# A change to a kernel

A Trainium2 kernel in raw Bass. Each change is traced through the code before it is run; then its result is given, and at the end why.

## The inputs

From the reference program:

~~~python
kernel_name = 'mk_flamingo_gated_d2_seqx_r8_cc55f9'
~~~

The reference program's inputs, by name, type and shape:

~~~text
x: float32 [16, 128, 128]
ctx_1024: float32 [16, 128, 128]
mask_BxS2_bf0: bool [16, 128]
g_xattn: float32 [2]
g_ffn: float32 [2]
L0_xattn_Wq: float32 [128, 128]
L0_xattn_bq: float32 [128]
L0_xattn_Wk: float32 [128, 128]
L0_xattn_bk: float32 [128]
L0_xattn_Wv: float32 [128, 128]
L0_xattn_bv: float32 [128]
L0_xattn_Wo: float32 [128, 128]
L0_xattn_bo: float32 [128]
L0_ffn_shared_up: float32 [1, 128, 512]
L0_ffn_shared_down: float32 [1, 512, 128]
L0_ffn_routed_up: float32 [8, 128, 512]
L0_ffn_routed_down: float32 [8, 512, 128]
L0_ffn_router_w: float32 [128, 8]
L1_xattn_Wq: float32 [128, 1024]
L1_xattn_Wk: float32 [128, 1024]
L1_xattn_Wv: float32 [128, 1024]
L1_xattn_Wo: float32 [1024, 128]
L1_xattn_bo: float32 [128]
L1_ffn_gate_w: float32 [8, 128]
L1_ffn_gate_b: float32 [8]
L1_ffn_w1: float32 [8, 512, 128]
L1_ffn_b1: float32 [8, 512]
L1_ffn_w2: float32 [8, 128, 512]
L1_ffn_b2: float32 [8, 128]
~~~

## The kernel

This version passes the check below. Parts that the changes do not touch are left out, as marked.

~~~python
from contextlib import ExitStack
import numpy as np
import concourse.bass as bass
from concourse import mybir
F32 = mybir.dt.float32
BF16 = mybir.dt.bfloat16
U8 = mybir.dt.uint8
I32 = mybir.dt.int32
ALU = mybir.AluOpType
ACT = mybir.ActivationFunctionType
AX = mybir.AxisListType.X
B, S, D = 16, 128, 128
HEADS = 16
DK = D // HEADS
DH = 64
INNER = HEADS * DH
F = 512
FC = F // 128
E = 8
# ... lines 20 to 25 stand in the diff
R = 8
ROWS = (D + 2, 2 * D + 1)
NTILES = [(uses * B * S + E * 127) // 128 for uses in (2, 1)]
EPS = 1e-5
FMAX = float(np.finfo(np.float32).max)
class Tools:
    def __init__(self, nc, ctx, tag, used):
        self.nc, self.ctx, self.tag, self.used = nc, ctx, tag, used
    def sb(self, name, shape, dt=F32):
        return self.ctx.enter_context(self.nc.sbuf_tensor(f"{self.tag}_{name}", shape, dt))
    def ps(self, name, shape, dt=F32):
        return self.ctx.enter_context(self.nc.psum_tensor(f"{self.tag}_{name}", shape, dt))
    def sem(self, name):
        self.used.append(self.nc.alloc_semaphore(f"{self.tag}_{name}"))
        return self.used[-1]
# ... lines 41 to 44 left out
def start_phase(nc, k, w):
    with ExitStack() as ctx:
# ... lines 47 to 52 left out
        def _(sp):
            sp.dma_start(k.x[:, :, :], w["xr"]).then_inc(x_loaded, 16)
            sp.dma_start(k.graw[:, 0:2], w["g_xattn"].partition_broadcast(128)).then_inc(loaded, 16)
            sp.dma_start(k.graw[:, 2:4], w["g_ffn"].partition_broadcast(128)).then_inc(loaded, 16)
            sp.dma_start(k.ident[:, :], w["ident"]).then_inc(loaded, 16)
            for dst, src in [(k.wq0[:, :], w["wq0"]), (k.wk0[:, :], w["wk0"]), (k.wv0[:, :], w["wv0"]), (k.bqkv0[:, :], w["bqkv0"]),
                             (k.headmask[:, :], w["headmask"]), (k.wo0[:, :, :], w["wo0"]),
                             (k.bo0[:, :], w["bo0"].partition_broadcast(128))]:
                sp.dma_start(dst, src).then_inc(k.att0_in, 16)
# ... lines 62 to 67 left out
        def _(dve):
            nc.vector.memset(k.half[:, :], -0.5)
            dve.wait_ge(x_loaded, 16)
            with dve.Fori(0, GROUPS) as g:
                for s in range(GB):
                    nc.vector.bn_stats(k.stats[:, GB * g + s, :], k.x[:, GB * g + s, :])
def norm_stats(nc, dve, k, own, ready):
    m0, m1 = k.stats[:, :, 1], k.stats[:, :, 4]
    v0, v1 = k.stats[:, :, 2], k.stats[:, :, 5]
    nc.vector.tensor_tensor(k.mean[:, :], m0, m1, ALU.add).then_inc(own, 1)
    nc.vector.tensor_tensor(k.diff[:, :], m0, m1, ALU.subtract).then_inc(own, 1)
    nc.vector.tensor_tensor(k.var[:, :], v0, v1, ALU.add).then_inc(own, 1)
# ... lines 80 to 86 left out
def invert_std(nc, k, ready):
    for g in range(GROUPS):
        own = slice(GB * g, GB * g + GB)
        nc.gpsimd.tensor_tensor(k.rstd[:, own], k.var[:, own], k.half[:, own], ALU.pow).then_inc(ready, 1)
def attention_phase(nc, k, w, layer):
    first = layer == 0
    scale = float(np.float32(1.0) / np.sqrt(np.float32(DK if first else DH)))
    earlier = list(k.used)
    OC = 1 if first else HEADS * DH // 128
    gate = 2 * 0 + layer
    with ExitStack() as ctx:
        t = Tools(nc, ctx, f"att{layer}", k.used)
        if first:
            wo, bo, wq, wk, wv, bqkv, headmask = k.wo0, k.bo0, k.wq0, k.wk0, k.wv0, k.bqkv0, k.headmask
            bq = t.sb("bq", [128, 1])
            bv = t.sb("bv", [128, S])
        else:
            wo, bo, wv, wqk, causal, hidden = k.wo1, k.bo1, k.wv1, k.wqk, k.causal, k.hidden
        ctxT = [t.sb(f"ctxT{i}", [128, S]) for i in range(2)]
        xn = [t.sb(f"xn{i}", [128, D]) for i in range(2)]
        xnT = [t.sb(f"xnT{i}", [128, S]) for i in range(2)]
        if first:
            qT = [t.sb(f"qT{i}", [128, U, S]) for i in range(2)]
            kraw = [t.sb(f"kraw{i}", [128, S]) for i in range(2)]
            kT = [t.sb(f"kT{i}", [128, G, S]) for i in range(2)]
            v = [t.sb(f"v{i}", [128, G, U, G, DK]) for i in range(2)]
        else:
            qT = [t.sb(f"qT{i}", [128, HEADS, S]) for i in range(2)]
            v = [t.sb(f"v{i}", [128, INNER]) for i in range(2)]
            bias = [t.sb(f"bias{i}", [128, S]) for i in range(2)]
        oT = [t.sb(f"oT{i}", [128, OC, S]) for i in range(2)]
        probs = [t.sb(f"probs{i}", [128, G, S]) for i in range(2 * U)]
# ... lines 119 to 121 left out
        pT = [t.sb(f"pT{i}", [128, G, S]) for i in range(2)]
        sc_ps = [t.ps(f"sc_ps{i}", [128, G, S]) for i in range(4 if first else 2)]
        t_ps = [t.ps(f"t_ps{i}", [128, G, S]) for i in range(1 if first else 2)]
        SB, TB = len(sc_ps), len(t_ps)
        q_ps = t.ps("q_ps", [128, G, S])
        kv_ps = q_ps if first else t.ps("kv_ps", [128, G, S])
        o_ps = t.ps("o_ps", [128, G, S])
        y_ps = t.ps("y_ps", [128, G, S])
        weights = k.att0_in if first else k.att1_in
        ctx_in = [t.sem(f"ctx_in{i}") for i in range(2)]
# ... lines 132 to 137 left out
        q_made, q_ready = t.sem("q_made"), t.sem("q_ready")
        v_made, v_ready = t.sem("v_made"), t.sem("v_ready")
# ... lines 140 to 153 left out
        spread = [q_ps, kv_ps, o_ps, y_ps]
        QE = 1 if first else U
        VE = 1 if first else 2
        def batch(i, par, ahead=0):
            return 2 * i + par + ahead, (par + ahead) % 2
# ... lines 159 to 161 left out
        def _(sp):
            experts = [(k.wup[:, :, :], w[f"up{layer}"]), (k.wdn[:, :, :, :], w[f"down{layer}"])]
            biases = [] if first else [(k.b1[:, :, :], w["b1"]), (k.b2[:, :, :], w["b2"].partition_broadcast(128))]
            for par in range(2):
                sp.dma_start(ctxT[par][:, :], w["ctxT"][par]).then_inc(ctx_in[par], 16)
            for dst, src in experts:
                sp.dma_start(dst, src).then_inc(k.w_in[layer], 16)
            sp.dma_start(k.slots[layer].bitcast(I32), w[f"padding{layer}"]).then_inc(k.slots_set, 16)
            for dst, src in biases:
                sp.dma_start(dst, src).then_inc(k.bias_in, 16)
            with sp.Fori(1, PAIRS) as i:
                for par in range(2):
                    b, _p = batch(i, par)
                    if first:
                        sp.wait_ge(v_made, b - 1)
                    else:
                        sp.wait_ge(sc_made, U * (b - 1))
                    sp.dma_start(ctxT[par][:, :], w["ctxT"][b]).then_inc(ctx_in[par], 16)
        NW = 7 if first else 5
        @block.tensor
        def _(pe):
            def x_transpose(i, par, ahead):
                b, q = batch(i, par, ahead)
                pe.wait_ge(xn_ready, b + 1)
                if first and not (isinstance(b, int) and b == 0):
                    pe.wait_ge(q_ready, b)
                    pe.wait_ge(v_ready, 1 if isinstance(b, int) and b == 1 else b - 1)
                elif not first:
                    pe.wait_ge(q_ready, QE * b)
                nc.tensor.transpose(q_ps[:, 0, :], xn[q][:, :], k.ident[:, :]).then_inc(xnT_made, 1)
            def project_q(i, par, ahead, g):
                b, q = batch(i, par, ahead)
# ... lines 194 to 198 left out
                if g or not (isinstance(b, int) and b == 0):
                    pe.wait_ge(q_ready, QE * b + g)
                for hh in range(G):
                    mm = nc.tensor.matmul(q_ps[:, hh, :], wqk[:, G * g + hh, :], xnT[q][:, :], start=True, stop=True)
                mm.then_inc(q_made, 1)
            def project_k(i, par, ahead):
                b, q = batch(i, par, ahead)
                pe.wait_ge(ctx_in[q], 16 * (turns(i, par, ahead) + 1))
                pe.wait_ge(xnT_ready, b + 1)
                nc.tensor.matmul(kv_ps[:, 0, :], wk[:, :], ctxT[q][:, :], start=True, stop=True).then_inc(k_made, 1)
            def project_v(i, par, ahead, half):
                b, q = batch(i, par, ahead)
                if first:
                    if isinstance(b, int):
                        pe.wait_ge(q_ready, min(b + 2, B) if b else 1)
                    else:
                        pe.wait_ge(q_ready, b + 2)
# ... lines 216 to 223 stand in the diff
                b, q = batch(i, par, ahead)
                if first:
                    pe.wait_ge(q_ready, b + 1)
                    pe.wait_ge(k_ready, b + 1)
                else:
                    pe.wait_ge(q_ready, QE * b + g + 1)
                    pe.wait_ge(ctx_in[q], 16 * (turns(i, par, ahead) + 1))
                if g >= SB or not (isinstance(b, int) and b == 0):
                    pe.wait_ge(exp_done if first else masked, U * b + g - SB + 1)
                if first:
                    nc.tensor.matmul(sc_ps[g % SB][:, :, :].rearrange("p a b -> p (a b)"), qT[q][:, g, :],
                                     kT[q][:, :, :].rearrange("p a b -> p (a b)"), start=True, stop=True).then_inc(sc_made, 1)
                    return
                for hh in range(G):
                    mm = nc.tensor.matmul(sc_ps[g % SB][:, hh, :], qT[q][:, G * g + hh, :], ctxT[q][:, :],
                                          start=True, stop=True)
                mm.then_inc(sc_made, 1)
            def turn_probs(i, par, g):
                b, q = batch(i, par)
                pe.wait_ge(probs_ready, U * b + g + 1)
                if g >= TB or not (isinstance(b, int) and b == 0):
                    pe.wait_ge(pT_ready, U * b + g - TB + 1)
                for hh in range(G):
                    mm = nc.tensor.transpose(t_ps[g % TB][:, hh, :], probs[U * q + g][:, hh, :], k.ident[:, :])
                mm.then_inc(pT_made, 1)
# ... lines 249 to 255 stand in the diff
                    for hh in range(G):
                        mm = nc.tensor.matmul(o_ps[32 * g:32 * g + 32, 0, :],
                                              v[q][:, hh, g, :, :].rearrange("p a b -> p (a b)"),
                                              pT[g % 2][:, hh, :], start=(hh == 0), stop=(hh == G - 1))
                else:
                    if g or not (isinstance(b, int) and b == 0):
                        pe.wait_ge(o_ready, U * b + g)
# ... lines 263 to 269 stand in the diff
                b, q = batch(i, par, ahead)
                pe.wait_ge(o_ready, (b + 1) if first else U * (b + 1))
                if not (isinstance(b, int) and b == 0):
                    pe.wait_ge(x_ready, b)
                elif first:
                    pe.wait_ge(bo_full, 1)
                for c in range(OC):
                    mm = nc.tensor.matmul(y_ps[:, 0, :], oT[q][:, c, :], wo[:, c, :], start=(c == 0), stop=(c == OC - 1))
                mm.then_inc(y_made, 1)
            def pair(i, is_first, is_last):
# ... lines 280 to 285 stand in the diff
                            values(i, par, 0, g - 1)
                        elif has_before:
                            values(i, par, -1, U - 1)
                        if g == 0 and not is_last:
# ... lines 290 to 298 stand in the diff
                                if g == 1:
                                    project_k(i, par, 2)
                                if g == 2:
                                    project_q(i, par, 2, 0)
                            else:
                                if g:
                                    project_q(i, par, 2, g - 1)
                                if g == 3:
                                    project_q(i, par, 2, 3)
                        if g < U - 1:
                            if has_next:
                                scores(i, par, 1, g + 1)
                        elif not is_last:
                            scores(i, par, 2, 0)
            pe.wait_ge(weights, 16 * NW)
            if first:
# ... lines 315 to 320 left out
                    project_q(0, par, 0, 0)
                    if par == 0:
                        project_v(0, par, 0, 0)
                for g in range(U):
                    scores(0, 0, 0, g)
            else:
                pe.wait_ge(k.wqk_ready, U)
                for par in range(2):
                    pe.wait_ge(xn_ready, par + 1)
# ... lines 330 to 359 stand in the diff
            project_out(PAIRS, 0, -1)
        @block.scalar
        def _(act):
            def take_xnT(i, par, ahead, src=q_ps[:, 0, :]):
                b, q = batch(i, par, ahead)
                act.wait_ge(xnT_made, b + 1)
                if not (isinstance(i, int) and i == 0 and ahead == 0):
                    act.wait_ge(q_made, QE * (b - 1))
                nc.scalar.activation(xnT[q][:, :], src, ACT.Copy).then_inc(xnT_ready, 1)
            def take_k(i, par, ahead):
                b, q = batch(i, par, ahead)
                act.wait_ge(k_made, b + 1)
# ... lines 372 to 380 stand in the diff
                    dst = v[q][:, :, :, :, :].rearrange("p h u c d -> p (h u c d)")
                    out = bass.AP(tensor=dst.tensor, offset=dst.offset,
                                  ap=[dst.ap[0], [D + DK, G], [G * DK, U], [1, DK]])
                    src = kv_ps[:, 0, :].rearrange("p (u h d) -> p h u d", u=U, h=G)
# ... lines 385 to 391 stand in the diff
                if first:
                    if not (isinstance(i, int) and i == 0 and ahead == 0):
                        act.wait_ge(sc_made, U * (b - 1))
                    for u in range(U):
                        r = 32 * u
                        last = nc.scalar.activation(qT[q][r:r + 32, u, :], q_ps[r:r + 32, 0, :], ACT.Identity,
                                                    bias=bq[r:r + 32, :], scale=-scale)
                    last.then_inc(q_ready, 1)
                    return
                if not (isinstance(i, int) and i == 0 and ahead == 0):
                    act.wait_ge(sc_made, U * (b - 2) + g + 1)
                nc.scalar.activation(qT[q][:, G * g:G * g + G, :], bank[:, :, :], ACT.Copy).then_inc(q_ready, 1)
            def exponentials(i, par, ahead, g):
                b, q = batch(i, par, ahead)
# ... lines 406 to 408 left out
                if first and not (isinstance(i, int) and i == 0 and par + ahead < 2):
                    act.wait_ge(pT_made, n - 2 * U + 1)
                for hh in range(G):
                    src = sc_ps[g % SB] if first else p
                    last = nc.scalar.activation(p[:, hh, :], src[:, hh, :], ACT.Exp, bias=low[U * q + g][:, hh:hh + 1],
                                                scale=-1.0, accum_out=total[U * q + g][:, hh:hh + 1])
                last.then_inc(exp_done, 1)
            def take_pT(i, par, g):
                b, q = batch(i, par)
                act.wait_ge(pT_made, U * b + g + 1)
                if g >= 2 or not (isinstance(b, int) and b == 0):
                    act.wait_ge(o_made, U * b + g - 1)
                nc.scalar.activation(pT[g % 2][:, :, :], t_ps[g % TB][:, :, :], ACT.Copy).then_inc(pT_ready, 1)
# ... lines 422 to 435 stand in the diff
                                if g == 1:
                                    take_k(i, par, 2)
                                if g == 2:
                                    take_q(i, par, 2, 0)
                            else:
                                if g:
                                    take_q(i, par, 2, g - 1)
                                if g == 3:
                                    take_q(i, par, 2, 3)
                        if has_next:
                            exponentials(i, par, 1, g)
            if first:
# ... lines 448 to 450 left out
                for par in range(2):
                    take_xnT(0, par, 0)
                    take_k(0, par, 0)
                    take_q(0, par, 0, 0)
                    if par == 0:
                        take_v(0, par, 0, 0)
                for g in range(U):
                    exponentials(0, 0, 0, g)
            else:
                for par in range(2):
# ... lines 461 to 473 stand in the diff
        def _(pool):
            if first:
                for q in range(2):
                    nc.gpsimd.memset(v[q][:, :, :, :, :], 0.0).then_inc(zeros_set, 1)
            pool.wait_ge(var_ready, 1)
            invert_std(nc, k, rstd_ready)
            pool.wait_ge(weights, 16 * NW)
            if first:
# ... lines 482 to 485 left out
            def mask_k(i, par, ahead):
                b, q = batch(i, par, ahead)
                pool.wait_ge(kraw_ready, b + 1)
                if not (isinstance(i, int) and i == 0 and ahead == 0):
                    pool.wait_ge(sc_made, U * (b - 1))
                nc.gpsimd.tensor_tensor(kT[q][:, :, :], rows(kraw[q][:, :], G), wide(headmask[:, :], S),
                                        ALU.mult).then_inc(k_ready, 1)
            def normalize(i, par, ahead, g):
                b, q = batch(i, par, ahead)
                pool.wait_ge(inv_ready, U * b + g + 1)
                p = probs[U * q + g][:, :, :]
                nc.gpsimd.tensor_tensor(p, p, wide(inv[U * q + g][:, :], S), ALU.mult).then_inc(probs_ready, 1)
            def pair(i, is_last):
                for par in range(2):
                    has_next = not (is_last and par == 1)
                    for g in range(U):
                        if g == 0:
                            normalize(i, par, 0, U - 1)
                        elif has_next:
                            normalize(i, par, 1, g - 1)
                        if g == 1 and first and not is_last:
                            mask_k(i, par, 2)
# ... lines 508 to 512 left out
            pair(0, False)
            with pool.Fori(1, PAIRS - 1) as i:
                pair(i, False)
            pair(PAIRS - 1, True)
        @block.vector
        def _(dve):
            def norm(i, par, ahead):
                b, q = batch(i, par, ahead)
                if not (isinstance(i, int) and i == 0 and ahead == 0):
                    dve.wait_ge(xnT_made, b - 1)
                if isinstance(b, int):
# ... lines 524 to 527 left out
            def make_bias(i, par, ahead):
                b, q = batch(i, par, ahead)
                if not (isinstance(i, int) and i == 0 and ahead == 0):
# ... lines 531 to 533 left out
            def find_low(i, par, ahead, g):
                b, q = batch(i, par, ahead)
# ... lines 536 to 538 left out
                if not (isinstance(i, int) and i == 0 and par + ahead < 2):
# ... lines 540 to 548 left out
            def take_pT(i, par, g):
                b, q = batch(i, par)
                dve.wait_ge(pT_made, U * b + g + 1)
                if g >= 2 or not (isinstance(b, int) and b == 0):
                    dve.wait_ge(o_made, U * b + g - 1)
                nc.vector.tensor_copy(pT[g % 2][:, :, :], t_ps[g % TB][:, :, :]).then_inc(pT_ready, 1)
            def invert(i, par, ahead, g):
                b, q = batch(i, par, ahead)
                dve.wait_ge(exp_done, U * b + g + 1)
                nc.vector.reciprocal(inv[U * q + g][:, :], total[U * q + g][:, :]).then_inc(inv_ready, 1)
            def take_o(i, par, ahead, g):
                b, q = batch(i, par, ahead)
                dve.wait_ge(o_made, U * b + g + 1)
                if not (isinstance(i, int) and i == 0 and par + ahead < 2):
                    dve.wait_ge(y_made, b - 1)
                if first:
                    nc.vector.tensor_copy(oT[q][:, 0, :], o_ps[:, 0, :]).then_inc(o_ready, 1)
                else:
                    nc.vector.tensor_copy(oT[q][:, 2 * g:2 * g + 2, :], o_ps[:, 0:2, :]).then_inc(o_ready, 1)
            def finish(i, par, ahead):
                b, q = batch(i, par, ahead)
# ... lines 570 to 572 left out
            def row_stats(i, par, ahead):
                b, q = batch(i, par, ahead)
                dve.wait_ge(x_ready, b + 1)
                nc.vector.bn_stats(k.stats[:, b, :], k.x[:, b, :]).then_inc(stats_ready, 1)
            def pair(i, is_first, is_last):
                for par in range(2):
                    has_before = not (is_first and par == 0)
                    has_next = not (is_last and par == 1)
                    for g in range(U):
                        if g == 0 and not is_last:
                            norm(i, par, 2)
                        if has_next:
                            find_low(i, par, 1, g)
                        if first:
                            take_pT(i, par, g)
                        if g == 0:
                            invert(i, par, 0, U - 1)
                        elif has_next:
                            invert(i, par, 1, g - 1)
                        if first:
                            if g == 0 and has_before:
                                take_o(i, par, -1, U - 1)
                        else:
                            if g:
                                take_o(i, par, 0, g - 1)
                            elif has_before:
                                take_o(i, par, -1, U - 1)
                            if g == 3 and not is_last:
                                make_bias(i, par, 2)
                        if g == 1 and has_before:
                            finish(i, par, -1)
                        if g == 2 and has_before:
                            row_stats(i, par, -1)
# ... lines 606 to 629 left out
            pair(0, True, False)
            with dve.Fori(1, PAIRS - 1) as i:
                pair(i, False, False)
            pair(PAIRS - 1, False, True)
            take_o(PAIRS, 0, -1, U - 1)
            finish(PAIRS, 0, -1)
            row_stats(PAIRS, 0, -1)
            dve.wait_ge(stats_ready, B)
def experts_phase(nc, k, w, layer):
    first = layer == 0
# ... lines 640 to 645 left out
    with ExitStack() as ctx:
# ... lines 647 to 649 left out
        iota_tile = t.sb("iota_tile", [128, NT])
        edges = t.sb("edges", [128, B])
        earlier = t.sb("earlier", [128, E, E])
        before = t.sb("before", [128, 128])
        before16, ones16 = t.sb("before16", [128, 128], BF16), t.sb("ones16", [128, 128], BF16)
        ids = t.sb("ids", [128, PICKS, B], I32)
        rowbuf = [t.sb(f"rowbuf{p}", [128, B, ROW]) for p in range(PICKS)]
        xT = t.sb("xT", [128, B, S])
        if first:
# ... lines 659 to 664 stand in the diff
        pr, o1, o2, tmp = (t.sb(n, [128, B, E]) for n in ("pr", "o1", "o2", "tmp"))
        top, total, m1, i1, m2, i2 = (t.sb(n, [128, B]) for n in ("top", "total", "m1", "i1", "m2", "i2"))
        uses = t.sb("uses", [128, B, E], BF16)
        tiles, uses_of, starts, ends = (t.sb(n, [128, E]) for n in ("tiles", "uses_of", "starts", "ends"))
        tiles_before = t.sb("tiles_before", [128, E, E])
        slot = [t.sb(f"slot{p}", [128, B], I32) for p in range(PICKS)]
        at = t.sb("at", [128, NT, E])
        tile_e = t.sb("tile_e", [128, NT])
        tile_i = t.sb("tile_i", [128, NT], I32)
# ... lines 674 to 683 left out
        bank = [t.ps(f"bank{i}", [128, 512]) for i in range(8)]
        tr_ps = bank[6][:, 0:128]
        lg_ps = bank[7][:, 0:B * E].rearrange("p (b e) -> p b e", e=E)
        first_tr_ps = [bank[6], bank[4]]
        rank_ps, count_ps = bank[5][:, 0:B * E], bank[6][:, 0:B * E]
        sup_ps, sdn_ps = bank[0:4], bank[4:6]
        up_ps, y_ps = bank[0:4], bank[4:6]
        consts, shared_in = t.sem("consts"), t.sem("shared_in")
        norm_own, var_ready, rstd_ready = t.sem("norm_own"), t.sem("var_ready"), t.sem("rstd_ready")
        xnT_made, xT_ready = t.sem("xnT_made"), t.sem("xT_ready")
        counts16_ready, counted, copied, tails_ready = (t.sem(n) for n in ("counts16_ready", "counted", "copied", "tails_ready"))
        rows_ready, lg_made, shifted, e_ready, own = (t.sem(n) for n in ("rows_ready", "lg_made", "shifted", "e_ready", "own"))
        uses_ready, rank_made, slots_ready, ids_set, scattered, plan_ready = (
            t.sem(n) for n in ("uses_ready", "rank_made", "slots_ready", "ids_set", "scattered", "plan_ready"))
# ... lines 698 to 704 stand in the diff
        tile_out = [t.sem(f"tile_out{i}") for i in range(R)]
        xt_made, xt_ready, upb_ready, upw_ready, up_made, hT_ready, y_made, y_ready = (
            t.sem(n) for n in ("xt_made", "xt_ready", "upb_ready", "upw_ready", "up_made", "hT_ready", "y_made", "y_ready"))
        if first:
            z_in = [t.sem(f"z_in{g}") for g in range(GROUPS)]
            z_summed, z_added, stats_ready = t.sem("z_summed"), t.sem("z_added"), t.sem("stats_ready")
        else:
            yb_ready = t.sem("yb_ready")
        block = ctx.enter_context(nc.Block())
        NC = 7 if first else 8
        def all_tiles(step, engine):
            for r in range(R):
                step(r, 0, r, True)
            with engine.Fori(1, NT // R) as i:
# ... lines 719 to 722 left out
        def left(tile):
            return NT - 1 - tile if isinstance(tile, int) else 3
        @block.sync
        def _(sp):
            loads = [(router[:, :], w[f"router{layer}"]), (iota[:, :], w["iota"].partition_broadcast(128)),
                     (iota_tile[:, :], w["iota_tile"][0:NT].partition_broadcast(128)),
                     (edges[:, :], w["edges"].partition_broadcast(128)), (before[:, :], w["before"]),
                     (earlier[:, :, :], w["earlier"].partition_broadcast(128)), (ids[:, :, :], w["ids"][:, 0:PICKS, :])]
            if not first:
                loads += [(router_b[:, :], w["router_b1"].partition_broadcast(128))]
            for dst, src in loads:
                sp.dma_start(dst, src).then_inc(consts, 16)
            if first:
                sp.dma_start(sup[:, :], w["shared_up"]).then_inc(shared_in, 16)
# ... lines 737 to 742 stand in the diff
                    sp.dma_start(dst, src).then_inc(k.att1_in, 16)
            sp.wait_ge(scattered, 16 * PICKS * B)
            def load(tile, i, r, is_first):
                if not is_first:
                    sp.wait_ge(tile_out[r], 16 * i)
                sp.dma_start(xin[r][:, :], slots_dram[tile]).then_inc(tile_in[r], 16)
            all_tiles(load, sp)
            for r in range(R):
                sp.wait_ge(tile_out[r], 16 * len(range(r, NT, R)))
            if first:
                for g in range(GROUPS):
                    for p in range(PICKS):
                        src = out_dram[p * B + GB * g:p * B + GB * g + GB].rearrange("b s d -> s b d")
                        sp.dma_start(z[:, p, GB * g:GB * g + GB, :], src).then_inc(z_in[g], 16)
        @block.tensor
        def _(pe):
            def turn_group(g):
                if g >= 2:
                    pe.wait_ge(xT_ready, g - 1)
                for s in range(GB):
                    b = GB * g + s
                    pe.wait_ge(rows_ready, b + 1)
                    mm = nc.tensor.transpose(first_tr_ps[g % 2][:, S * s:S * s + S], rowbuf[0][:, b, 0:D], k.ident[:, :])
                mm.then_inc(xnT_made, 1)
            def logits(g):
                pe.wait_ge(xT_ready, g + 1)
                for b in range(GB * g, GB * g + GB):
                    mm = nc.tensor.matmul(lg_ps[:, b, :], xT[:, b, :], router[:, :], start=True, stop=True)
                mm.then_inc(lg_made, 1)
# ... lines 772 to 777 left out
            def shared_up(g, chunks=range(FC)):
                pe.wait_ge(xT_ready, g + 1)
                for c in chunks:
                    if g:
                        pe.wait_ge(sh_ready, FC * (g - 1) + c + 1)
                    nc.tensor.matmul(sup_ps[c][:, :], sup[:, 128 * c:128 * c + 128],
                                     xT[:, GB * g:GB * g + GB, :].rearrange("p a b -> p (a b)"),
                                     start=True, stop=True).then_inc(sup_made, 1)
            def shared_down(g):
# ... lines 787 to 789 left out
                for s in range(GB):
                    for c in range(FC):
                        mm = nc.tensor.matmul(sdn_ps[g % 2][:, 128 * s:128 * s + 128], shT[g % 2][:, c, S * s:S * s + S],
                                              sdown[:, c, :], start=(c == 0), stop=(c == FC - 1))
                mm.then_inc(sdn_made, 1)
            def ranks():
# ... lines 796 to 800 left out
                for back in range(1, B):
                    mm = nc.tensor.matmul(rank_ps[:, back * E:], ones16[:, :], u[:, 0:(B - back) * E], start=False, stop=(back == B - 1))
                mm.then_inc(rank_made, 1)
            if first:
# ... lines 805 to 809 left out
                shared_down(0)
                pe.wait_ge(slots_ready, PICKS)
                for g in range(1, GROUPS):
                    if g + 1 < GROUPS:
                        shared_up(g + 1)
                    shared_down(g)
                pe.wait_ge(qk_in, 32)
                for u in range(U):
                    for hh in range(G):
# ... lines 819 to 825 stand in the diff
            pe.wait_ge(plan_ready, 1)
            pe.wait_ge(k.w_in[layer], 32)
            def turn_x(tile, i, r):
                pe.wait_ge(tile_in[r], 16 * (i + 1))
                if not (isinstance(tile, int) and tile == 0):
                    pe.wait_ge(xt_ready, tile)
                nc.tensor.transpose(tr_ps, xin[r][:, 0:D], k.ident[:, :]).then_inc(xt_made, 1)
            def expert_of(tile):
                at = tile_i[0:1, tile:tile + 1] if isinstance(tile, int) else tile_i[0:1, bass.ds(tile, 1)]
                return pe.value_load(at, min_val=0, max_val=E - 1)
            def up(tile, r):
                pe.wait_ge(xt_ready, tile + 1)
                pe.wait_ge(upw_ready, tile + 1)
                if not (isinstance(tile, int) and tile < 4):
                    pe.wait_ge(hT_ready, tile - 3)
                for c in range(FC):
                    mm = nc.tensor.matmul(up_ps[r % 4][:, 128 * c:128 * c + 128], upw[r % 4][:, 128 * c:128 * c + 128],
                                          xt[r % 2][:, :], start=True, stop=True)
                mm.then_inc(up_made, 1)
            def down(tile, r):
                e = expert_of(tile)
                pe.wait_ge(hT_ready, tile + 1)
                if not (isinstance(tile, int) and tile < 2):
                    pe.wait_ge(y_ready, tile - 1)
                for c in range(FC):
                    mm = nc.tensor.matmul(y_ps[r % 2][:, 0:D], hT[r % 2][:, c, :], k.wdn[:, e, c, :], start=(c == 0), stop=(c == FC - 1))
                mm.then_inc(y_made, 1)
# ... lines 853 to 864 left out
        def _(act):
            if not first:
                nc.scalar.activation(rowbuf[0][:, :, D + 1:], k.x[:, :, :], ACT.Copy).then_inc(tails_ready, 1)
            for g in range(GROUPS):
                act.wait_ge(xnT_made, g + 1)
                nc.scalar.activation(xT[:, GB * g:GB * g + GB, :].rearrange("p b s -> p (b s)"), first_tr_ps[g % 2][:, :],
                                     ACT.Copy).then_inc(xT_ready, 1)
            if first:
                act.wait_ge(rows_ready, B)
                nc.scalar.activation(rowbuf[1][:, :, 0:D], rowbuf[0][:, :, 0:D], ACT.Copy).then_inc(copied, 1)
            act.wait_ge(shifted, 1)
            nc.scalar.activation(pr[:, :, :], pr[:, :, :], ACT.Exp).then_inc(e_ready, 1)
            if not first:
                act.wait_ge(weight_ready, 1)
                for b in range(B):
                    nc.scalar.activation(rowbuf[0][:, b, 0:D], rowbuf[0][:, b, 0:D], ACT.Copy,
                                         scale=weight[:, b:b + 1]).then_inc(weighted, 1)
            if first:
                for g in range(GROUPS):
                    if g >= 2:
                        act.wait_ge(sdn_made, g - 1)
                    for c in range(FC):
                        act.wait_ge(sup_made, FC * g + c + 1)
                        nc.scalar.activation(shT[g % 2][:, c, :], sup_ps[c][:, :], ACT.Gelu).then_inc(sh_ready, 1)
                for u in range(U):
# ... lines 890 to 895 stand in the diff
                    act.wait_ge(up_made, tile - 1)
                nc.scalar.activation(xt[r % 2][:, :], tr_ps, ACT.Copy).then_inc(xt_ready, 1)
            def hidden(tile, r):
                if not first:
                    act.wait_ge(upb_ready, tile + 1)
                act.wait_ge(up_made, tile + 1)
                if not (isinstance(tile, int) and tile < 2):
                    act.wait_ge(y_made, tile - 1)
                if first:
# ... lines 905 to 956 left out
        def _(dve):
            V = nc.vector
            norm_stats(nc, dve, k, norm_own, var_ready)
            with dve.Fori(0, GROUPS) as g:
# ... lines 961 to 1037 left out
            def expert_of(tile):
                at = tile_i[0:1, tile:tile + 1] if isinstance(tile, int) else tile_i[0:1, bass.ds(tile, 1)]
                return dve.value_load(at, min_val=0, max_val=E - 1)
            def fetch(tile, r):
                e = expert_of(tile)
                if not (isinstance(tile, int) and tile < 4):
# ... lines 1044 to 1080 left out
def flamingo(nc, w):
    with ExitStack() as ctx:
# ... lines 1083 to 1090 left out
        k.half = t.sb("half", [128, B])
        k.stats = t.sb("stats", [128, B, 6])
        k.mean, k.diff, k.var, k.rstd = (t.sb(n, [128, B]) for n in ("mean", "diff", "var", "rstd"))
        k.wq0, k.wk0, k.wv0, k.bo0 = (t.sb(n, [128, D]) for n in ("wq0", "wk0", "wv0", "bo0"))
        k.wo0 = t.sb("wo0", [128, 1, D])
        k.bqkv0, k.headmask = t.sb("bqkv0", [128, 3]), t.sb("headmask", [128, G])
        k.att0_in = t.sem("att0_in")
        k.wo1, k.bo1 = t.sb("wo1", [128, INNER // 128, D]), t.sb("bo1", [128, D])
        k.wv1 = t.sb("wv1", [128, INNER])
# ... lines 1100 to 1106 stand in the diff
        k.w_in = [t.sem(f"w_in{i}") for i in range(2)]
        k.bias_in = t.sem("bias_in")
        k.slots = [nc.dram_tensor(f"slots{i}", (NTILES[i], 128, ROWS[i]), F32, kind="Internal").ap() for i in range(2)]
        k.outs = [nc.dram_tensor("outs0", (2 * B + NTILES[0], S, D), F32, kind="Internal").ap(), w["out"]]
        k.slots_set = t.sem("slots_set")
        start_phase(nc, k, w)
        for layer in range(2):
            attention_phase(nc, k, w, layer)
            experts_phase(nc, k, w, layer)
def kernel(x, ctx_1024, mask_BxS2_bf0, g_xattn, g_ffn, L0_xattn_Wq, L0_xattn_bq, L0_xattn_Wk, L0_xattn_bk,
# ... lines 1117 to 1125 left out
    for layer in range(2):
        padding[layer][:, :, D] = (2 - layer) * B * S + np.arange(128 * NTILES[layer]).reshape(-1, 128)
    data = {
        "xr": a(x).transpose(1, 0, 2),
        "ctxT": a(ctx_1024).transpose(0, 2, 1),
# ... lines 1131 to 1134 left out
        "causal": np.where(np.arange(S)[None] > np.arange(S)[:, None], np.float32(FMAX), np.float32(0)),
# ... lines 1136 to 1139 left out
        "wqT1": a(L1_xattn_Wq).reshape(D, HEADS, DH).transpose(2, 1, 0),
        "wkT1": a(L1_xattn_Wk).reshape(D, HEADS, DH).transpose(2, 1, 0),
        "wv1": a(L1_xattn_Wv),
        "wo1": a(L1_xattn_Wo).reshape(INNER // 128, 128, D).transpose(1, 0, 2), "bo1": a(L1_xattn_bo),
# ... lines 1144 to 1155 left out
        "ids": (np.arange(S)[:, None, None] + 128 * (np.arange(2)[None, :, None] * B + np.arange(B)[None, None])).astype(np.int32),
# ... lines 1157 to 1164 left out
    w["out"] = nc.dram_tensor("out", (B + NTILES[1], S, D), F32, kind="ExternalOutput").ap()
# ... lines 1166 to 1168 left out
~~~

## The check

Each version is built for the chip and then run in the instruction-level simulator with its race detector on. The run must end, and the outputs must be finite and agree with the reference within bounds. A version can fail by a data race, a semaphore race, a deadlock, NaN or inf, wrong values, a read of memory that it has not written, or a refusal by the build. The simulator fills memory that was never written with NaN and refuses most reads of bytes that still belong to an earlier tile.

## Change 1, to the kernel above

~~~diff
--- before.py
+++ after.py
@@ -20,6 +20,7 @@
 G = 4
 U = HEADS // G
 PAIRS = B // 2
+EARLY = 4
 GROUPS = 4
 GB = B // GROUPS
 GT = GB * S
@@ -216,8 +217,8 @@
                     nc.tensor.matmul(kv_ps[:, 0, :], ctxT[q][:, :], wv[:, :], start=True, stop=True).then_inc(v_made, 1)
                     return
                 pe.wait_ge(ctx_in[q], 16 * (turns(i, par, ahead) + 1))
-                if half or not (isinstance(b, int) and b == 0):
-                    pe.wait_ge(v_ready, VE * b + half)
+                if half or not (isinstance(b, int) and b == EARLY):
+                    pe.wait_ge(v_ready, VE * (b - EARLY) + half)
                 nc.tensor.matmul(kv_ps[:, :, :].rearrange("p a b -> p (a b)"), ctxT[q][:, :],
                                  wv[:, half * 512:half * 512 + 512], start=True, stop=True).then_inc(v_made, 1)
             def scores(i, par, ahead, g):
@@ -249,7 +250,11 @@
             def values(i, par, ahead, g):
                 b, q = batch(i, par, ahead)
                 pe.wait_ge(pT_ready, U * b + g + 1)
-                pe.wait_ge(v_ready, VE * b + VE)
+                early = not first and isinstance(b, int) and b < EARLY
+                if first:
+                    pe.wait_ge(v_ready, b + 1)
+                elif not early:
+                    pe.wait_ge(v_ready, VE * (b - EARLY) + VE)
                 if first:
                     if g == 0 and not (isinstance(b, int) and b == 0):
                         pe.wait_ge(o_ready, b)
@@ -263,7 +268,8 @@
                     for hh in range(G):
                         h = G * g + hh
                         r = 64 * (hh % 2)
-                        mm = nc.tensor.matmul(o_ps[r:r + 64, hh // 2, :], v[q][:, DH * h:DH * h + DH],
+                        values_h = k.v1[:, b, DH * h:DH * h + DH] if early else v[q][:, DH * h:DH * h + DH]
+                        mm = nc.tensor.matmul(o_ps[r:r + 64, hh // 2, :], values_h,
                                               pT[g % 2][:, hh, :], start=True, stop=True)
                 mm.then_inc(o_made, 1)
             def project_out(i, par, ahead):
@@ -280,6 +286,7 @@
                 for par in range(2):
                     has_before = not (is_first and par == 0)
                     has_next = not (is_last and par == 1)
+                    makes_v = has_next and (first or not isinstance(i, int) or 2 * i + par + 1 >= EARLY)
                     for g in range(U):
                         turn_probs(i, par, g)
                         if g:
@@ -290,9 +297,9 @@
                             x_transpose(i, par, 2)
                         if g == 1 and has_before:
                             project_out(i, par, -1)
-                        if g == (3 if first else 1) and has_next:
+                        if g == (3 if first else 1) and makes_v:
                             project_v(i, par, 1, 0)
-                        if g == 2 and has_next and not first:
+                        if g == 2 and makes_v and not first:
                             project_v(i, par, 1, 1)
                         if not is_last:
                             if first:
@@ -330,30 +337,24 @@
                     nc.tensor.transpose(t_ps[par][:, 0, :], xn[par][:, :], k.ident[:, :]).then_inc(xnT_made, 1)
                 def first_q(b, g):
                     pe.wait_ge(xnT_ready, b + 1)
-                    if b and g in (1, 2):
-                        pe.wait_ge(v_ready, g)
-                    elif b:
+                    if b:
                         pe.wait_ge(q_ready, g + 1)
                     for hh in range(G):
                         mm = nc.tensor.matmul(spread[g][:, hh, :], wqk[:, G * g + hh, :], xnT[b][:, :], start=True, stop=True)
                     mm.then_inc(q_made, 1)
-                def first_v(half):
-                    pe.wait_ge(ctx_in[0], 16)
-                    pe.wait_ge(q_ready, half + 2)
-                    nc.tensor.matmul(spread[1 + half][:, :, :].rearrange("p a b -> p (a b)"), ctxT[0][:, :],
-                                     wv[:, half * 512:half * 512 + 512], start=True, stop=True).then_inc(v_made, 1)
                 for g in range(U):
                     first_q(0, g)
-                for half in range(VE):
-                    scores(0, 0, 0, half)
-                    first_v(half)
+                for g in range(2):
+                    scores(0, 0, 0, g)
                 for g in range(U):
                     first_q(1, g)
                     if g < 2:
                         scores(0, 0, 0, g + 2)
             scores(0, 1, 0, 0)
             pair(0, True, False)
-            with pe.Fori(1, PAIRS - 1) as i:
+            if not first:
+                pair(1, False, False)
+            with pe.Fori(1 if first else EARLY // 2, PAIRS - 1) as i:
                 pair(i, False, False)
             pair(PAIRS - 1, False, True)
             values(PAIRS, 0, -1, U - 1)
@@ -372,9 +373,9 @@
                 if not (isinstance(i, int) and i == 0 and ahead == 0):
                     act.wait_ge(k_ready, b - 1)
                 nc.scalar.activation(kraw[q][:, :], kv_ps[:, 0, :], ACT.Identity, bias=bqkv[:, 1:2]).then_inc(kraw_ready, 1)
-            def take_v(i, par, ahead, half, bank=kv_ps):
-                b, q = batch(i, par, ahead)
-                act.wait_ge(v_made, VE * b + half + 1)
+            def take_v(i, par, ahead, half):
+                b, q = batch(i, par, ahead)
+                act.wait_ge(v_made, (b if first else VE * (b - EARLY) + half) + 1)
                 if not (isinstance(i, int) and i == 0 and par + ahead < 2):
                     act.wait_ge(o_made, U * (b - 1))
                 if first:
@@ -385,7 +386,7 @@
                     nc.scalar.activation(out, src, ACT.Copy).then_inc(v_ready, 1)
                 else:
                     nc.scalar.activation(v[q][:, half * 512:half * 512 + 512],
-                                         bank[:, :, :].rearrange("p a b -> p (a b)"), ACT.Copy).then_inc(v_ready, 1)
+                                         kv_ps[:, :, :].rearrange("p a b -> p (a b)"), ACT.Copy).then_inc(v_ready, 1)
             def take_q(i, par, ahead, g, bank=q_ps):
                 b, q = batch(i, par, ahead)
                 act.wait_ge(q_made, QE * b + g + 1)
@@ -422,14 +423,15 @@
             def pair(i, is_first, is_last):
                 for par in range(2):
                     has_next = not (is_last and par == 1)
+                    makes_v = has_next and (first or not isinstance(i, int) or 2 * i + par + 1 >= EARLY)
                     for g in range(U):
                         if not first:
                             take_pT(i, par, g)
                         if g == 0 and not is_last:
                             take_xnT(i, par, 2)
-                        if g == (3 if first else 1) and has_next:
+                        if g == (3 if first else 1) and makes_v:
                             take_v(i, par, 1, 0)
-                        if g == 2 and has_next and not first:
+                        if g == 2 and makes_v and not first:
                             take_v(i, par, 1, 1)
                         if not is_last:
                             if first:
@@ -461,13 +463,13 @@
                     take_xnT(0, par, 0, t_ps[par][:, 0, :])
                 for g in range(U):
                     take_q(0, 0, 0, g, spread[g])
-                for half in range(VE):
-                    take_v(0, 0, 0, half, spread[1 + half])
                 for g in range(U):
                     take_q(0, 1, 0, g, spread[g])
                     exponentials(0, 0, 0, g)
             pair(0, True, False)
-            with act.Fori(1, PAIRS - 1) as i:
+            if not first:
+                pair(1, False, False)
+            with act.Fori(1 if first else EARLY // 2, PAIRS - 1) as i:
                 pair(i, False, False)
             pair(PAIRS - 1, False, True)
         @block.gpsimd
@@ -659,6 +661,7 @@
             sup, sdown = t.sb("sup", [128, F]), t.sb("sdown", [128, FC, D])
             shT = [t.sb(f"shT{i}", [128, FC, GT]) for i in range(2)]
             wqT, wkT = t.sb("wqT", [DH, HEADS, D]), t.sb("wkT", [DH, HEADS, D])
+            ctxT = t.sb("ctxT", [128, EARLY, S])
         else:
             router_b = t.sb("router_b", [128, E])
             weight = t.sb("weight", [128, B])
@@ -698,7 +701,7 @@
         if not first:
             weight_ready, weighted = t.sem("weight_ready"), t.sem("weighted")
         if first:
-            qk_in, wqk_made = t.sem("qk_in"), t.sem("wqk_made")
+            qk_in, wqk_made, ctx_in, v1_made = t.sem("qk_in"), t.sem("wqk_made"), t.sem("ctx_in"), t.sem("v1_made")
             sup_made, sh_ready, sdn_made, sdn_taken = (t.sem(n) for n in ("sup_made", "sh_ready", "sdn_made", "sdn_taken"))
         tile_in = [t.sem(f"tile_in{i}") for i in range(R)]
         puts_begun = t.sem("puts_begun")
@@ -737,6 +740,7 @@
                 sp.dma_start(sdown[:, :, :], w["shared_down"]).then_inc(shared_in, 16)
                 for dst, src in [(wqT[:, :, :], w["wqT1"]), (wkT[:, :, :], w["wkT1"])]:
                     sp.dma_start(dst, src).then_inc(qk_in, 16)
+                sp.dma_start(ctxT[:, :, :], w["ctxT"][0:EARLY].rearrange("b d s -> d b s")).then_inc(ctx_in, 16)
                 for dst, src in [(k.wv1[:, :], w["wv1"]), (k.wo1[:, :, :], w["wo1"]),
                                  (k.bo1[:, :], w["bo1"].partition_broadcast(128)), (k.causal[:, :], w["causal"]),
                                  (k.hidden[:, :, :], w["mask"].partition_broadcast(128))]:
@@ -819,7 +823,14 @@
                         mm = nc.tensor.matmul(sup_ps[u][:, D * hh:D * hh + D], wqT[:, G * u + hh, :], wkT[:, G * u + hh, :],
                                               start=True, stop=True)
                     mm.then_inc(wqk_made, 1)
-                pe.wait_ge(k.wqk_ready, U)
+                pe.wait_ge(ctx_in, 16)
+                pe.wait_ge(k.att1_in, 16 * 5)
+                for n in range(2 * EARLY):
+                    b, half = divmod(n, 2)
+                    pe.wait_ge(k.wqk_ready, n + 1) if n < U else pe.wait_ge(k.v1_ready, n - U + 1)
+                    nc.tensor.matmul(sup_ps[n % U][:, :], ctxT[:, b, :], k.wv1[:, 512 * half:512 * half + 512],
+                                     start=True, stop=True).then_inc(v1_made, 1)
+                pe.wait_ge(k.v1_ready, 2 * EARLY)
                 pe.wait_ge(sdn_taken, GROUPS)
             else:
                 ranks()
@@ -890,6 +901,11 @@
                     act.wait_ge(wqk_made, u + 1)
                     nc.scalar.activation(k.wqk[:, G * u:G * u + G, :].rearrange("p h d -> p (h d)"), sup_ps[u][:, :],
                                          ACT.Copy).then_inc(k.wqk_ready, 1)
+                for n in range(2 * EARLY):
+                    b, half = divmod(n, 2)
+                    act.wait_ge(v1_made, n + 1)
+                    nc.scalar.activation(k.v1[:, b, 512 * half:512 * half + 512], sup_ps[n % U][:, :],
+                                         ACT.Copy).then_inc(k.v1_ready, 1)
             def take_x(tile, r):
                 act.wait_ge(xt_made, tile + 1)
                 if not (isinstance(tile, int) and tile < 2):
@@ -1100,7 +1116,8 @@
         k.wqk = t.sb("wqk", [128, HEADS, D])
         k.causal = t.sb("causal", [128, S])
         k.hidden = t.sb("hidden", [128, B, S], U8)
-        k.att1_in, k.wqk_ready = t.sem("att1_in"), t.sem("wqk_ready")
+        k.v1 = t.sb("v1", [128, EARLY, INNER])
+        k.att1_in, k.wqk_ready, k.v1_ready = t.sem("att1_in"), t.sem("wqk_ready"), t.sem("v1_ready")
         k.wup = t.sb("wup", [128, E, F])
         k.wdn = t.sb("wdn", [128, E, FC, D])
         k.b1, k.b2 = t.sb("b1", [128, E, FC]), t.sb("b2", [128, E, D])
~~~

### Trace

1. Hunks in diff order.
   - `EARLY = 4` is added.
   - `project_v`'s layer 1 wait becomes `VE * (b - EARLY) + half`.
   - `values` gains `early`, new `v_ready` waits, and an operand chosen between `k.v1[:, b, ...]` and `v[q]`.
   - `pair` on PE gains `makes_v`.
   - The layer 1 prologue loses `first_v` and its `v_ready` waits. `pair(1, ...)` is peeled and the Fori starts at 2.
   - On ACT, `take_v` is renumbered, `makes_v` is added, the prologue `take_v` is removed, and the same peel is made.
   - The layer 0 expert phase gains `ctxT` [128,4,128], `ctx_in` and `v1_made`, one DMA, eight matmuls into `sup_ps[n % U]` (banks 0 to 3), and eight ACT copies into `k.v1`.
   - `k.v1` [128,4,1024] F32 and `k.v1_ready` are added.

2. Operands and waits of the new expert-phase matmuls. `ctxT` is loaded by one SP DMA, and `ctx_in` reaches 16. `k.wv1` is one of five DMAs on `k.att1_in`: wv1, wo1, bo1, causal and hidden. `pe.wait_ge(k.att1_in, 16 * 5)` therefore needs all of them, and 80 also agrees with `NW = 5`. The Trainium skill states that only the full 16 of each DMA means its data landed, and 80 from five DMAs is exactly that. All of these DMAs are issued before `sp.wait_ge(scattered, ...)`, so PE cannot hold them up. The output is 128 by 512 fp32, which is one bank.

3. Can a new matmul overwrite a bank still being read? n=0..3 wait for `wqk_ready` 1..4, so the copy out of `sup_ps[n]` is done. n=4 waits for `v1_ready` 1, the copy of n=0 from bank 0; n=7 waits for 4, bank 3. Afterwards `pe.wait_ge(k.v1_ready, 2 * EARLY)` holds the expert `up_ps` matmuls until all eight copies are done. The old `wqk_ready` U wait is subsumed, because n=3 waits for 4. ACT runs the wqk copies, then the v1 copies with `v1_made` n+1; PE issues in the same order. No cycle is visible.

4. Space and semaphores. Growth is 16 KiB for `k.v1` through the whole kernel and 2 KiB for `ctxT` in one phase. Several allocations are left out, so no total can be formed. Three semaphores are added; the full count and the treatment of `k.used` are not printed either.

5. Prologue after removing `first_v`. The waits that left are `ctx_in[0]` 16, `q_ready` half+2, and `v_ready` g for g in 1, 2. Does `first_q(1, g)` still wait for its bank? `spread[g]` was last filled by `first_q(0, g)`, drained by ACT as `q_ready` g+1, and the new `if b:` waits exactly that for all four g. `scores(0,0,0,g)` carries its own `ctx_in[q]` wait. These banks are ordered.

6. First write of `o_ps` (`spread[2]`) in `values(0, 0, 0, 0)`: b=0, g=0, so no `o_ready` wait, and no `v_ready` wait now. Is `first_q(1, 2)` drained? It needs `q_ready` 7. Before it, in trip g=0 of `pair(0)`, `x_transpose(0, 0, 2)` has b=2 and executes `pe.wait_ge(q_ready, QE * b)` = 8. That covers `o_ps`, `y_ps` and `kv_ps`.

7. First `project_v` under the new numbering. `makes_v` needs `2*i + par + 1 >= 4`: `pair(0)` gives 1 and 2, so none; `pair(1)` gives 3 for par 0, none, and 4 for par 1. So batch 4 is made in `pair(1)`, par 1, into `v[0]`. half 0 with b == EARLY skips its wait, and step 6 shows `kv_ps` free. half 1 waits for `v_ready` 1. ACT's `take_v` waits for `v_made` 1 and 2. In the loop at i=2, par 0, b=5: `project_v` waits for `v_ready` 2 and 3, and `v[1]` is filled for the first time. PE and ACT agree on the counts.

8. Who reads `v[1]` before that? Calls to `values`, by trip:
   - `pair(0)`: b=0 for g 0..2 at par 0; at par 1, b=0 group 3, then b=1 groups 0..2.
   - `pair(1)`: b=1 group 3, b=2 groups 0..2, b=2 group 3, b=3 groups 0..2.
   - All of these have an integer i, so `early` is true and `k.v1[:, b, ...]` is read.
   - The last group of batch 3 is not among them. It falls to the next pair, by `elif has_before: values(i, par, -1, U - 1)` at g=0, par 0.

9. That next pair is the first trip of `pe.Fori(EARLY // 2, PAIRS - 1)`, i=2. Here i is a loop variable, and b = 2*i + 0 - 1, which equals 3 at run time but is not an `int` in Python. So `early = not first and isinstance(b, int) and b < EARLY` is False. The wait emitted is `v_ready >= VE * (b - EARLY) + VE` = 2*(3-4)+2 = 0, which passes at once. The operand is `v[q]` with q = (0 - 1) % 2 = 1, columns 64*12 up to 1024.

10. Was `v[1]` written by then? Layer 1 writes `v` only in `take_v`. Batches 1 and 3 no longer get one; batch 5 is the first with q=1. Its `project_v` stands at g=1 and g=2 of this same trip, behind the read at g=0. ACT's `take_v` also waits for `o_made` >= U*(5-1) = 16, which counts the very matmul that reads `v[1]`. So on every schedule the read precedes the first write. This also rules out a race between the two.

11. Which kind of failure does it give? `v[1]` is allocated afresh in the layer 1 `ExitStack`; its bytes either were never written or hold what an earlier phase's tensor left. The simulator refuses the latter read and fills the former with NaN. If stale finite bytes were let through, batch 3, heads 12 to 15 would come out wrong. A middle trip, i=3, has b=5 at group 3: the wait is 2*1+2 = 4, both halves of batch 5, and `v[1]` then holds batch 5. The last pair is also sound: `values(PAIRS, 0, -1, U-1)` has integer b=15 and waits for 24, while batches 4..15 give 12*2 = 24.

12. Layer 0 in the shared functions: `v_ready` b+1 equals the old VE*b+VE with VE=1; `makes_v` equals `has_next`; the Fori starts at 1. Unchanged.

13. Weighing: the expert-phase additions, bank hand-overs and counts hold. The certain fault is the carried-over group of batch 3 in the first loop trip, which reads unfilled `v[1]` with a wait of 0. Unprinted space is only a possible earlier refusal. The forecast is a refused or uninitialised read; NaN or wrong values are the lesser possibilities.

Verdict before the run: it reads memory that it has not written, or goes out of bounds (chance of passing: 4 in 100).

### Result

The version read memory that it had not written, or went out of bounds.

~~~text
RuntimeError: Attempt to read data for sbuf tensor att1_v1 (id: 165) accessed memory that's potentially conflicting with
  - ffn0_sup (line 36, 
~~~

## Trying a fix

Steps 9 and 10 found this fault. `att1_v1` is `v[1]`, not `k.v1`; its unfilled bytes still belong to `ffn0_sup`, and the message is cut there. The repair must give batch 3's group 3 an integer `b`; peeling PE's `pair(2)` does so, and ACT has no such choice.

~~~diff
--- before.py
+++ after.py
@@ -355,5 +355,6 @@
             if not first:
                 pair(1, False, False)
-            with pe.Fori(1 if first else EARLY // 2, PAIRS - 1) as i:
+                pair(2, False, False)
+            with pe.Fori(1 if first else EARLY // 2 + 1, PAIRS - 1) as i:
                 pair(i, False, False)
             pair(PAIRS - 1, False, True)
~~~

In the peeled `pair(2)`, `b` is the integer 3, so `values` reads `k.v1[:, 3, ...]`. Batch 4 still waits for `v_ready` 2, and `project_v` for batches 5 and 6 keeps waits 2 to 5. PE's loop starts at 3 while ACT's starts at 2, yet both run the same pairs, so counts match. No space is added. The remaining risk is a fault later in layer 1 that the refusal hid, which seems small. Chance of passing: 89 in 100.

The patched version passed the check.

The run confirms that the peeled `pair(2, False, False)` removes the refused read and that no later check fails; the patched version was not run on a chip. The patch cures the fault: batch 3's last group now reads the filled `k.v1[:, 3, ...]`. It adds no wait and keeps all four early batches, at the price of one more unrolled pair in the PE code. No other printed place needs the same mending. An integer `b` was not the only possible repair, as the text before the run had it: filling `v[1]` for batch 3 with a `project_v` and a `take_v`, with the counts shifted to match, would also serve, but batch 3 would then no longer be an early batch.

## Why change 1 failed

The rule comes from the code: a matmul may read `v[q]` only after `take_v` has filled it, and a wait for a count of 0 orders nothing. Before the change every batch had its own `take_v`, and `values` waited for `VE * b + VE`, which is 8 for batch 3, so the carried-over group found its values in place. On a chip, group 3 of batch 3 would use leftover bytes as values and come out wrong (not run).

The trace in hindsight. Steps 8 to 10 decided it and hold: the carried-over group, the non-integer b with a wait of 0, and the first `take_v` of `v[1]` behind `o_made` 16. The last wait also recounts correctly: 12 batches times 2 gives 24. Step 11 left open whether the read would be refused, give NaN or pass stale bytes; the run settled on a refusal. Step 4 left the space and semaphore totals open because lines are left out; the patched version adds neither and passed, so both fit.

To carry over. When a change picks a buffer by a Python test on the batch index and peels iterations for it, check the work that a pipelined loop's first trip carries over from the last peeled batch, since there the index is no longer an integer.
